# A change to a kernel

A Trainium2 kernel in raw Bass. Each change is traced through the code before it is run; then its result is given, and at the end why.

## The inputs

The reference program's inputs, by name, type and shape:

~~~text
x: float32 [6250, 512]
src: int32 [100000]
dst: int32 [100000]
L0_gnn_W_src: float32 [512, 512]
L0_gnn_b_src: float32 [512]
L0_gnn_W_dst: float32 [512, 512]
L0_gnn_b_dst: float32 [512]
L0_gnn_W_val: float32 [512, 512]
L0_gnn_b_val: float32 [512]
L0_gnn_attn_l: float32 [8, 64]
L0_gnn_attn_r: float32 [8, 64]
L0_ffn_Wr: float32 [512, 8]
L0_ffn_br: float32 [8]
L0_ffn_W1: float32 [8, 512, 256]
L0_ffn_b1: float32 [8, 256]
L0_ffn_W2: float32 [8, 256, 512]
L0_ffn_b2: float32 [8, 512]
~~~

## The kernel

This version passes the check below. Parts that the changes do not touch are left out, as marked.

~~~python
from contextlib import ExitStack
import concourse.bass as bass
from concourse import mybir
F32 = mybir.dt.float32
BF16 = mybir.dt.bfloat16
I32 = mybir.dt.int32
ALU = mybir.AluOpType
ACT = mybir.ActivationFunctionType
AX_X = mybir.AxisListType.X
RMAX = bass.bass_isa.ReduceOp.max
P = 128
N = 6250
E = 100000
D = 512
KC = D // P
H = 8
HD = D // H
NT = -(-N // P)
NLAST = N - (NT - 1) * P
ET = 784
EPAD = ET * P
# ... lines 22 to 30 stand in the diff
NX = 8
HID = 256
FT = NT + NX - 1
XROW = D + 2
# ... lines 35 to 41 stand in the diff
    def __call__(self, ins):
        ins.then_inc(self.sem, 1)
        self.n, self.made = self.n + 1, self.made + 1
        self.eng.wait_ge(self.sem, self.n)
def wait(eng, sem, value):
    if not isinstance(value, int) or value > 0:
        eng.wait_ge(sem, value)
def looped(eng, chain, first, last, body):
    per, base, before = (chain.per, chain.n, chain.made) if chain else (0, 0, 0)
    with eng.Fori(first, last) as k:
        if chain:
            chain.n = base + (k - first) * per
        body(k)
    if chain:
        assert chain.made - before == per
        chain.n = base + (last - first) * per
# ... lines 58 to 61 left out
        before = chain.made if chain else 0
# ... lines 63 to 73 left out
def carry_wait(dve, c):
    dve.tensor_scalar(c.junk[:, 0:1], c.junk[:, 1:2], 1.0, None, ALU.mult)
def tensors(nc, ctx, tag):
    sb = lambda name, shape, dt=F32: ctx.enter_context(nc.sbuf_tensor(f"{tag}_{name}", shape, dt))
    ps = lambda name, shape, dt=F32: ctx.enter_context(nc.psum_tensor(f"{tag}_ps_{name}", shape, dt))
    sem = lambda name: ctx.enter_context(nc.semaphore(f"{tag}_{name}"))
    return sb, ps, sem
def constants(nc, c):
    with ExitStack() as ctx:
# ... lines 83 to 86 left out
        def _(pool):
            pool.iota(c.lane_i[:, :], pattern=[[1, P]], base=0, channel_multiplier=0).then_inc(made, 1)
            pool.iota(c.part_i[:, :], pattern=[[0, 1]], base=0, channel_multiplier=1).then_inc(made, 1)
            pool.iota(c.step_i[:, :], pattern=[[P, SCH]], base=0, channel_multiplier=1).then_inc(made, 1)
            pool.iota(c.count_i[:, :], pattern=[[1, STEPS + 1]], base=0, channel_multiplier=0).then_inc(made, 1)
        @block.vector
        def _(dve):
# ... lines 94 to 102 left out
            link(dve.tensor_copy(c.part[:, :], c.part_i[:, :]))
            dve.tensor_scalar(c.ident[:, :], c.lane[:, :], c.part[:, 0:1], None, ALU.is_equal)
            dve.tensor_scalar(c.upper[:, :], c.lane[:, :], c.part[:, 0:1], None, ALU.is_gt)
def node_phase(nc, c, x, W_src, b_src, W_dst, b_dst, W_val, b_val, attn_l, attn_r, table):
    with ExitStack() as ctx:
        sb, ps, sem = tensors(nc, ctx, "nod")
# ... lines 109 to 121 left out
        row = sb("row", [P, 2, ROW])
        ps_t = [ps(f"t{i}", [P, D]) for i in range(2)]
        ps_v = [ps(f"v{i}", [P, D]) for i in range(2)]
        ps_e = [ps(f"e{i}", [P, 2 * H]) for i in range(2)]
        weights_in, weights_ready = sem("weights_in"), sem("weights_ready")
# ... lines 127 to 134 left out
        def _(sp):
# ... lines 136 to 138 left out
            for i, a in enumerate((attn_l, attn_r)):
                sp.dma_start(attn[:, i], a.rearrange("(o h) f -> o (h f)", o=1).broadcast_to([P, D])).then_inc(weights_in, 16)
            for i, b in enumerate((b_val, b_src, b_dst)):
                sp.dma_start(bias[:, i], b.rearrange("(o n) -> o n", o=1).broadcast_to([P, D])).then_inc(weights_in, 16)
            def load(i, r):
                wait(sp, xn_ready, i - 3)
                n = NLAST if isinstance(i, int) and i == NT - 1 else P
                sp.dma_start(xt[0:n, r], x[bass.ds(i * P, n), :]).then_inc(x_in[r], 16)
            def store(i, s):
                sp.wait_ge(row_ready, i + 1)
                sp.dma_start(table[bass.ds(i * P, P), :], row[:, s]).then_inc(row_out[s], 16)
# ... lines 150 to 159 left out
        def _(dve):
            link = Chain(dve, ordered)
            dve.wait_ge(weights_in, 16 * 8)
            for i in range(2):
                for k in range(KC):
                    link(dve.tensor_tensor(wlog[:, i, k], wlog[:, i, k], attn[:, i], ALU.mult))
                link(dve.tensor_tensor(bias[:, 1 + i], bias[:, 1 + i], attn[:, i], ALU.mult))
                for k in range(KC):
                    link(dve.tensor_reduce(wel[:, k, i], wlog[:, i, k].rearrange("p (h f) -> p h f", h=H), AX_X, ALU.add))
                ins = dve.tensor_reduce(bel[:, i], bias[:, 1 + i].rearrange("p (h f) -> p h f", h=H), AX_X, ALU.add)
                link(ins)
            dve.engine_nop().then_inc(weights_ready, 1)
            def normalise(i, r, turn):
                s = r % 2
                dve.wait_ge(x_in[r], 16 * (turn + 1))
# ... lines 175 to 180 left out
                wait(dve, transposed, i - 1)
                dve.tensor_scalar(xn[:, s], xt[:, r], mv[:, s, 0:1], rstd[:, s], ALU.subtract, ALU.mult).then_inc(xn_ready, 1)
            def evacuate(i, s, turn):
                dve.wait_ge(projected, i + 1)
                wait(dve, row_out[s], 16 * turn)
                link(dve.tensor_tensor(c.logit[:, bass.ds(i * 2 * H, 2 * H)], ps_e[s][:, :],
                                       bel[:, :, :].rearrange("p a h -> p (a h)"), ALU.add))
                dve.tensor_scalar(row[:, s, D:ROW], c.logit[:, bass.ds(i * 2 * H, H)], 1.0, None, ALU.mult)
                dve.tensor_tensor(row[:, s, 0:D], ps_v[s][:, :], bias[:, 0], ALU.add).then_inc(row_ready, 1)
            normalise(0, 0, 0)
            normalise(1, 1, 0)
            def step(i, r, k):
                if exists(i + 2):
                    normalise(i + 2, (r + 2) % 4, k + (r + 2) // 4)
                evacuate(i, r % 2, 2 * k + r // 2)
            tiles(dve, link, NT, 4, step)
        @block.scalar
        def _(act):
# ... lines 199 to 201 left out
            def copy(i, s):
                act.wait_ge(transposed, i + 1)
                wait(act, projected, i - 1)
# ... lines 205 to 215 left out
        def _(pe):
            def transpose(i, s):
                pe.wait_ge(xn_ready, i + 1)
                wait(pe, copied, i - 1)
                for k in range(KC):
                    ins = pe.transpose(ps_t[s][:, k * P:(k + 1) * P], xn[:, s, k * P:(k + 1) * P], c.ident[:, :])
                ins.then_inc(transposed, 1)
            def project(i, s):
                pe.wait_ge(copied, i + 1)
                wait(pe, row_ready, i - 1)
                for k in range(KC):
                    pe.matmul(ps_v[s][:, :], xT[:, s, k * P:(k + 1) * P], wval[:, k], start=k == 0, stop=k == KC - 1)
                for k in range(KC):
                    ins = pe.matmul(ps_e[s][:, :], xT[:, s, k * P:(k + 1) * P],
                                    wel[:, k].rearrange("p a h -> p (a h)"), start=k == 0, stop=k == KC - 1)
                ins.then_inc(projected, 1)
            pe.wait_ge(weights_ready, 1)
# ... lines 233 to 238 left out
def edge_phase(nc, c, src, dst, src_pad, dst_pad):
    with ExitStack() as ctx:
        sb, ps, sem = tensors(nc, ctx, "edg")
        pad = sb("pad", [1, 2, EPAD - E], I32)
        dst_i = sb("dst_i", [P, ET], I32)
# ... lines 244 to 246 left out
        last_i = sb("last_i", [P, NT], I32)
        last = sb("last", [P, NT])
        lcol_i = sb("lcol_i", [NT, 1], I32)
        lcol = sb("lcol", [NT, 1])
        block_of = sb("block_of", [P, SCH, 1])
        tile_f = sb("tile_f", [P, SCH])
        tile_i = sb("tile_i", [P, SCH], I32)
        rows_i = sb("rows_i", [P, 2, SCH, P], I32)
# ... lines 255 to 264 stand in the diff
        z2 = sb("z2", [P, NT, H])
        rest = sb("rest", [P, NT * 2 * H])
        ps_c = ps("c", [P, NT])
        ps_l = ps("l", [NT, 1])
        ps_b = ps("b", [1, 2, 512])
        ps_r = [ps(f"r{i}", [P, P]) for i in range(2)]
        pads_ready, padded, dst_in = sem("pads_ready"), sem("padded"), sem("dst_in")
        counted, summed, tiles_ready = sem("counted"), sem("summed"), sem("tiles_ready")
# ... lines 273 to 278 left out
        def _(sp):
            sp.dma_start(src_pad[0:E].rearrange("(a b) -> a b", b=800), src.rearrange("(a b) -> a b", b=800)).then_inc(padded, 16)
            sp.dma_start(dst_pad[0:E].rearrange("(a b) -> a b", b=800), dst.rearrange("(a b) -> a b", b=800)).then_inc(padded, 16)
            sp.wait_ge(pads_ready, 2)
            sp.dma_start(src_pad[E:EPAD].rearrange("(o n) -> o n", o=1), pad[:, 0]).then_inc(padded, 16)
            sp.dma_start(dst_pad[E:EPAD].rearrange("(o n) -> o n", o=1), pad[:, 1]).then_inc(padded, 16)
            sp.wait_ge(padded, 64)
            sp.dma_start(dst_i[:, :], dst_pad.rearrange("(p n) -> p n", p=P)).then_inc(dst_in, 16)
        @block.gpsimd
# ... lines 288 to 294 stand in the diff
            pool.wait_ge(tiles_ready, 1)
            for which, pad_rows in enumerate((src_pad, dst_pad)):
                for ch in range(SCH):
                    pool.indirect_dma_start(
                        out=rows_i[:, which, ch], out_offset=None, in_=pad_rows.rearrange("(t e) -> t e", e=P),
                        in_offset=bass.IndirectOffsetOnAxis(ap=tile_i[:, ch:ch + 1], axis=0)).then_inc(rows_in, 16)
            pool.wait_ge(rows_in, 16 * 2 * SCH)
        @block.vector
        def _(dve):
            link = Chain(dve, ordered)
            el = c.logit[:, :].rearrange("p (t a h) -> p t a h", a=2, h=H)
            link(dve.tensor_reduce(top[:, 0], el[:, :, 0].rearrange("p t h -> p h t"), AX_X, ALU.max))
# ... lines 307 to 314 stand in the diff
                end = float(P * (b + 1)) if b < NT - 1 else float(2 * FAR)
                link(dve.tensor_scalar(scratch[:, :], dst_f[:, :], end, 0.0, ALU.is_lt, ALU.add, accum_out=below[:, b]))
            dve.engine_nop().then_inc(counted, 1)
            dve.wait_ge(summed, 1)
            for n, ints, out, add in ((ps_c[:, :], last_i[:, :], last[:, :], c.count[:, 0:NT]),
                                      (ps_l[:, :], lcol_i[:, :], lcol[:, :], c.part[0:NT, 0:1])):
                link(dve.tensor_scalar(out, n, -1.0, 0.0, ALU.add, ALU.max))
                link(dve.tensor_copy(ints, out))
                link(dve.tensor_scalar(ints, ints, 7, None, ALU.arith_shift_right))
                link(dve.tensor_copy(out, ints))
                link(dve.tensor_tensor(out, out, add, ALU.add))
            for ch in range(SCH):
                link(dve.tensor_scalar(scratch[:, 0:NT], last[:, :], c.step[:, ch:ch + 1], 0.0, ALU.is_lt, ALU.add,
                                       accum_out=block_of[:, ch]))
            link(dve.tensor_tensor(tile_f[:, :], c.step[:, :], block_of[:, :, 0], ALU.subtract))
            link(dve.tensor_scalar(tile_f[:, :], tile_f[:, :], float(ET - 1), None, ALU.min))
            dve.tensor_copy(tile_i[:, :], tile_f[:, :]).then_inc(tiles_ready, 1)
            dve.tensor_scalar(passed[:, :], c.count[0:NT, :], lcol[:, 0:1], None, ALU.is_gt).then_inc(passed_ready, 1)
            dve.wait_ge(brow_done, 1)
            link(dve.tensor_copy(brow[:, 0:512], ps_b[:, 0, :]))
# ... lines 335 to 346 stand in the diff
            link(dve.scalar_tensor_tensor(shift, z[:, :, :], NEG_SLOPE, z[:, :, :], ALU.mult, ALU.max))
            link(dve.tensor_copy(rest[:, :], c.logit[:, :]))
            rests = rest[:, :].rearrange("p (t l) -> p t l", t=NT)
            parts = c.logit3[:, 0:NT * 6 * H].rearrange("p (t a l) -> p t a l", t=NT, a=3)
            dve.memset(c.logit3[:, NT * 6 * H:], 0.0)
            for part in range(3):
                link(dve.tensor_copy(parts[:, :, part], rests))
                if part < 2:
                    link(dve.tensor_tensor(rests, rests, parts[:, :, part], ALU.subtract))
            dve.wait_ge(rows_in, 16 * 2 * SCH)
            link(dve.tensor_copy(rows_f[:, :, :, :], rows_i[:, :, :, :]))
            link(dve.tensor_scalar(block_of[:, :, :], block_of[:, :, :], float(P), None, ALU.mult))
            for ch in range(SCH):
                ins = dve.tensor_scalar(rows_f[:, 1, ch], rows_f[:, 1, ch], block_of[:, ch], None, ALU.subtract)
            link(ins)
            dve.engine_nop().then_inc(rows_ready, 1)
            for n in range(2 * SCH):
                dve.wait_ge(turned, n + 1)
                out = c.step_src if n < SCH else c.step_dst
                ch = n % SCH
                dve.tensor_copy(out[:, ch * P:(ch + 1) * P], ps_r[n % 2][:, :]).then_inc(kept, 1)
        @block.tensor
        def _(pe):
            pe.wait_ge(counted, 1)
            pe.matmul(ps_c[:, :], c.ones[:, :], below[:, :, 0], start=True, stop=True)
            pe.matmul(ps_l[:, :], below[:, :, 0], c.ones[:, 0:1], start=True, stop=True).then_inc(summed, 1)
            pe.wait_ge(passed_ready, 1)
            pe.matmul(ps_b[:, 0, :], c.ones[0:NT, 0:1], passed[:, 0:512], start=True, stop=True)
            pe.matmul(ps_b[:, 1, 0:STEPS + 1 - 512], c.ones[0:NT, 0:1], passed[:, 512:STEPS + 1],
                      start=True, stop=True).then_inc(brow_done, 1)
            pe.wait_ge(rows_ready, 1)
            for n in range(2 * SCH):
                wait(pe, kept, n - 1)
                pe.transpose(ps_r[n % 2][:, :], rows_f[:, n // SCH, n % SCH], c.ident[:, :]).then_inc(turned, 1)
def message_phase(nc, c, table, sums):
    with ExitStack() as ctx:
        sb, ps, sem = tensors(nc, ctx, "msg")
        index = sb("index", [P, Q, G], I32)
        rows = sb("rows", [P, Q, G, ROW])
        lane16 = sb("lane16", [P, P], BF16)
        ident16 = sb("ident16", [P, P], BF16)
        hot16 = sb("hot16", [P, Q, G, P], BF16)
# ... lines 389 to 404 stand in the diff
        hot_ready, hot_turned, hot_copied = sem("hot_ready"), sem("hot_turned"), sem("hot_copied")
        er_ready, logits_ready, weights_ready = sem("er_ready"), sem("logits_ready"), sem("weights_ready")
        messages_ready, summed = sem("messages_ready"), sem("summed")
        widened, staged, first_part, parts_ready = sem("widened"), sem("staged"), sem("first_part"), sem("parts_ready")
        block_done, block_read, out_free = sem("block_done"), sem("block_read"), sem("out_free")
        block_out = [sem(f"block_out{i}") for i in range(2)]
        ordered, filled = sem("ordered"), sem("filled")
        block = ctx.enter_context(nc.Block())
        @block.sync
        def _(sp):
            sp.sem_inc(out_free, 2)
            def store(b, s, turn):
                sp.wait_ge(block_read, b + 1)
                sp.dma_start(sums[bass.ds(b * P, P), :], out[:, s * SUM:(s + 1) * SUM]).then_inc(block_out[s], 16)
                sp.wait_ge(block_out[s], 16 * (turn + 1))
# ... lines 420 to 425 left out
        def _(pool):
            pool.memset(junk[:, :], 0.0).then_inc(filled, 1)
            pool.wait_ge(filled, 1)
            def gather(g, q):
                pool.wait_ge(indexed, g + 1)
                pool.tensor_tensor(junk[:, q:q + 1], junk[:, Q:Q + 1], junk[:, Q:Q + 1], ALU.add).then_inc(filled, 1)
                for j in range(G):
                    pool.indirect_dma_start(
                        out=rows[:, q, j], out_offset=None, in_=table,
                        in_offset=bass.IndirectOffsetOnAxis(ap=index[:, q, j:j + 1], axis=0)).then_inc(gathered[q], 16)
            def one_pass(k):
                for q in range(Q):
# ... lines 438 to 444 stand in the diff
            dve.tensor_copy(ident16[:, :], c.ident[:, :])
            link(dve.tensor_copy(lane16[:, :], c.lane[:, :]))
            def hots(g, q):
                wait(dve, summed, g - Q + 1)
# ... lines 449 to 465 stand in the diff
                dve.tensor_tensor(parts[:, :, 2], less[:, b], parts[:, :, 1], ALU.subtract).then_inc(parts_ready, 1)
            def messages(g, q, b):
                dve.wait_ge(weights_ready, g + 1)
# ... lines 469 to 501 stand in the diff
                act.copy(hot[:, q], hot16[:, q]).then_inc(widened, 1)
            def copy_turned(g, b):
# ... lines 504 to 519 stand in the diff
            blocks_read = act.alloc_register("blocks_read")
# ... lines 521 to 530 stand in the diff
                            half = act.snap((b & 1) * SUM)
                            act.copy(out[:, bass.ds(half, D)], ps_sum[:, :])
                            act.copy(out[:, bass.ds(half + D, 3 * H)], ps_den[:, :]).then_inc(block_read, 1)
                            act.reg_add(blocks_read, blocks_read, 1)
                        with act.Else():
# ... lines 536 to 557 stand in the diff
        def _(pe):
            def turn(g, q, b):
                pe.wait_ge(hot_ready, g + 1)
                wait(pe, hot_copied, g - 1)
# ... lines 562 to 593 stand in the diff
                            if j == G - 1:
# ... lines 595 to 619 stand in the diff
    with ExitStack() as ctx:
        sb, ps, sem = tensors(nc, ctx, "upd")
        wr = sb("wr", [P, KC, NX])
        brb = sb("brb", [P, NX])
        agg = sb("agg", [P, 4, SUM])
        xt = sb("xt", [P, 4, D])
        den = sb("den", [P, 2, H])
        rst = sb("rst", [P, 2, D])
# ... lines 628 to 633 left out
        ps_t = [ps(f"t{i}", [P, D]) for i in range(2)]
        ps_r = [ps(f"r{i}", [P, NX]) for i in range(2)]
# ... lines 636 to 644 left out
        def _(sp):
            sp.dma_start(wr[:, :, :], Wr.rearrange("(k p) n -> p k n", p=P)).then_inc(weights_in, 16)
            sp.dma_start(brb[:, :], br.rearrange("(o n) -> o n", o=1).broadcast_to([P, NX])).then_inc(weights_in, 16)
            def load(i, r):
                wait(sp, added, i - 3)
                n = NLAST if isinstance(i, int) and i == NT - 1 else P
                sp.dma_start(agg[:, r], sums[bass.ds(i * P, P), :]).then_inc(tile_in[r], 16)
                sp.dma_start(xt[0:n, r], x[bass.ds(i * P, n), :]).then_inc(tile_in[r], 16)
            def store(i, s):
                sp.wait_ge(xn_ready, i + 1)
                sp.dma_start(x1_rows[bass.ds(i * P, P), :], row[:, s]).then_inc(row_out[s], 16)
# ... lines 656 to 665 left out
        def _(dve):
            link = Chain(dve, ordered)
            dve.wait_ge(weights_in, 32)
            def update(i, r, k):
                s, turn = r % 2, 2 * k + r // 2
                dve.wait_ge(tile_in[r], 32 * (k + 1))
                link(dve.tensor_reduce(den[:, s], agg[:, r, D:SUM].rearrange("p (a h) -> p h a", a=3), AX_X, ALU.add))
                link(dve.tensor_scalar(den[:, s], den[:, s], 1e-16, None, ALU.max))
                link(dve.reciprocal(den[:, s], den[:, s]))
                link(dve.tensor_tensor(rst[:, s].rearrange("p (h f) -> p h f", h=H),
                                       agg[:, r, 0:D].rearrange("p (h f) -> p h f", h=H),
                                       den[:, s].unsqueeze(2).broadcast_to([P, H, HD]), ALU.mult))
                wait(dve, row_out[s], 16 * turn)
                dve.tensor_tensor(row[:, s, 0:D], xt[:, r], rst[:, s], ALU.add).then_inc(added, 1)
# ... lines 680 to 683 left out
            def normalise(i, s):
# ... lines 685 to 687 left out
                wait(dve, transposed, i - 1)
                dve.tensor_scalar(xn[:, s], row[:, s, 0:D], mv[:, s, 0:1], row[:, s, D + 1:XROW],
                                  ALU.subtract, ALU.mult).then_inc(xn_ready, 1)
            def keep_routes(i, s):
                dve.wait_ge(routed, i + 1)
                dve.tensor_tensor(c.route[:, bass.ds(i * NX, NX)], ps_r[s][:, :], brb[:, :], ALU.add).then_inc(routes_read, 1)
# ... lines 694 to 704 left out
        def _(act):
# ... lines 706 to 708 left out
            def copy(i, s):
                act.wait_ge(transposed, i + 1)
                wait(act, routed, i - 1)
# ... lines 712 to 722 left out
        def _(pe):
            def transpose(i, s):
                pe.wait_ge(xn_ready, i + 1)
                wait(pe, copied, i - 1)
                for k in range(KC):
                    ins = pe.transpose(ps_t[s][:, k * P:(k + 1) * P], xn[:, s, k * P:(k + 1) * P], c.ident[:, :])
                ins.then_inc(transposed, 1)
            def route(i, s):
                pe.wait_ge(copied, i + 1)
                wait(pe, routes_read, i - 1)
                for k in range(KC):
                    ins = pe.matmul(ps_r[s][:, :], xT[:, s, k * P:(k + 1) * P], wr[:, k], start=k == 0, stop=k == KC - 1)
                ins.then_inc(routed, 1)
# ... lines 736 to 742 left out
def route_phase(nc, c):
    with ExitStack() as ctx:
        sb, ps, sem = tensors(nc, ctx, "rou")
# ... lines 746 to 753 left out
        tiles_i = sb("tiles_i", [P, NX], I32)
        cum = sb("cum", [P, NX])
        base = sb("base", [P, NX])
        slot = sb("slot", [P, NT])
        slot_i = sb("slot_i", [P, NT], I32)
        expert_f = sb("expert_f", [1, FT])
        node_i = sb("node_i", [P, NT], I32)
        node1 = sb("node1", [P, NT])
        row_i = sb("row_i", [P, NT], I32)
# ... lines 763 to 767 left out
        ps_in = ps("in", [P, NT * NX])
        ps_tot = ps("tot", [P, NT * NX])
        ps_list = ps("list", [P, FT])
# ... lines 771 to 774 left out
        def _(pool):
            pool.iota(node_i[:, :], pattern=[[P, NT]], base=1, channel_multiplier=1).then_inc(made, 1)
        @block.vector
        def _(dve):
# ... lines 779 to 781 left out
            dve.tensor_scalar(beyond[:, :], c.part[:, :], float(NLAST), None, ALU.is_ge)
            link(dve.tensor_scalar(rank8[:, :], c.lane[:, 0:NX], -1.0, float(NX), ALU.mult, ALU.add))
            link(dve.tensor_reduce(best[:, :], route, AX_X, ALU.max))
            link(dve.tensor_tensor(score[:, :, :], route, best[:, :].unsqueeze(2).broadcast_to([P, NT, NX]), ALU.is_equal))
            ranks = rank8[:, :].unsqueeze(1).broadcast_to([P, NT, NX])
            link(dve.tensor_tensor(score[:, :, :], score[:, :, :], ranks, ALU.mult))
            link(dve.tensor_reduce(best[:, :], score[:, :, :], AX_X, ALU.max))
            link(dve.tensor_tensor(chosen[:, :, :], ranks, best[:, :].unsqueeze(2).broadcast_to([P, NT, NX]), ALU.is_equal))
# ... lines 790 to 793 left out
            for e in range(NX):
                link(dve.tensor_tensor_scan(upto[:, :, e], tot[:, :, e], zeros[:, :], 0.0, ALU.add, ALU.add))
            link(dve.tensor_scalar(tiles[:, :], upto[:, NT - 1], float(P - 1), None, ALU.add))
# ... lines 797 to 799 left out
            link(dve.tensor_tensor_scan(cum[:, :], tiles[:, :], zeros[:, 0:NX], 0.0, ALU.add, ALU.add))
            link(dve.tensor_tensor(base[:, :], cum[:, :], tiles[:, :], ALU.subtract))
            link(dve.tensor_scalar(base[:, :], base[:, :], float(P), None, ALU.mult))
            link(dve.tensor_tensor(upto[:, :, :], upto[:, :, :], tot, ALU.subtract))
            link(dve.tensor_tensor(upto[:, :, :], upto[:, :, :], ps_in[:, :].rearrange("p (t e) -> p t e", e=NX), ALU.add))
            link(dve.tensor_tensor(upto[:, :, :], upto[:, :, :], base[:, :].unsqueeze(1).broadcast_to([P, NT, NX]), ALU.add))
            link(dve.tensor_tensor(upto[:, :, :], upto[:, :, :], chosen[:, :, :], ALU.mult))
            link(dve.tensor_reduce(slot[:, :], upto[:, :, :], AX_X, ALU.add))
            link(dve.tensor_scalar(beyond[:, :], beyond[:, :], float(FAR), None, ALU.mult))
            link(dve.tensor_tensor(slot[:, NT - 1:NT], slot[:, NT - 1:NT], beyond[:, :], ALU.add))
# ... lines 810 to 816 left out
            for t in range(NT):
                wait(dve, listed, t - 1)
                dve.tensor_scalar(value[:, t % 2], c.count[:, 0:FT], tile_of[:, t:t + 1], node1[:, t:t + 1],
                                  ALU.is_equal, ALU.mult)
                dve.tensor_scalar(place[:, t % 2], c.lane[:, :], row_of[:, t:t + 1], None, ALU.is_equal).then_inc(placed, 1)
            link(dve.memset(expert_f[:, :], 0.0))
            for e in range(NX):
                link(dve.scalar_tensor_tensor(expert_f[:, :], c.count[0:1, 0:FT], cum[0:1, e:e + 1], expert_f[:, :],
                                              ALU.is_ge, ALU.add))
            link(dve.tensor_scalar(expert_f[:, :], expert_f[:, :], float(NX - 1), None, ALU.min))
            link(dve.tensor_copy(c.expert[:, :], expert_f[:, :]))
            dve.wait_ge(listed, NT)
            link(dve.tensor_scalar(listed_f[:, 0], ps_list[:, :], 0.0, float(NT * P), ALU.is_equal, ALU.mult))
            link(dve.scalar_tensor_tensor(listed_f[:, 1], ps_list[:, :], -1.0, listed_f[:, 0], ALU.add, ALU.add))
# ... lines 831 to 840 left out
def ffn_phase(nc, c, x1_rows, W1, b1, W2, b2, y):
    R = 8
    HC = HID // P
    with ExitStack() as ctx:
        sb, ps, sem = tensors(nc, ctx, "ffn")
# ... lines 846 to 849 left out
        rows = sb("rows", [P, R, XROW])
# ... lines 851 to 855 left out
        ps_x = [ps(f"x{i}", [P, D]) for i in range(2)]
        ps_h = ps("h", [P, 2, HID])
        ps_t = ps("t", [P, 2, HID])
        ps_y = [ps(f"y{i}", [P, D]) for i in range(2)]
# ... lines 860 to 867 left out
        def _(sp):
            sp.dma_start(b1b[:, :], b1.rearrange("(o e) n -> o (e n)", o=1).broadcast_to([P, NX * HID])).then_inc(w_in, 16)
            sp.dma_start(b2b[:, :], b2.rearrange("(o e) n -> o (e n)", o=1).broadcast_to([P, NX * D])).then_inc(w_in, 16)
# ... lines 871 to 874 left out
        def _(pool):
            def gather(t):
                if t >= R:
                    pool.wait_ge(y_ready, t - R + 1)
                pool.indirect_dma_start(out=rows[:, t % R], out_offset=None, in_=x1_rows,
                                        in_offset=bass.IndirectOffsetOnAxis(ap=c.nodes[:, t:t + 1], axis=0)).then_inc(gathered[t % R], 16)
            for t in range(R):
                gather(t)
            for t in range(FT):
                pool.wait_ge(y_ready, t + 1)
                pool.indirect_dma_start(out=y, out_offset=bass.IndirectOffsetOnAxis(ap=c.nodes[:, t:t + 1], axis=0),
                                        in_=yo[:, t % 2], in_offset=None, bounds_check=N - 1,
                                        oob_is_err=False).then_inc(y_out[t % 2], 16)
                if t + R < FT:
                    gather(t + R)
# ... lines 890 to 892 left out
        def _(dve):
            link = Chain(dve, ordered)
            def normalise(t, r, turn):
                dve.wait_ge(gathered[r], 16 * (turn + 1))
                wait(dve, x_turned, t - 1)
                dve.tensor_scalar(xn[:, r % 2], rows[:, r, 0:D], rows[:, r, D:D + 1], rows[:, r, D + 1:XROW],
                                  ALU.subtract, ALU.mult).then_inc(xn_ready, 1)
            def hidden(t, s, e):
                dve.wait_ge(h_done, t + 1)
                wait(dve, h_turned, t - 1)
                dve.tensor_tensor(h[:, s], ps_h[:, s], b1b[:, bass.ds(e * HID, HID)], ALU.add).then_inc(h_ready, 1)
            def result(t, r, e, turn):
                s = r % 2
                dve.wait_ge(y_done, t + 1)
                wait(dve, y_out[s], 16 * turn)
                link(dve.tensor_tensor(yo[:, s], ps_y[s][:, :], b2b[:, bass.ds(e * D, D)], ALU.add))
                dve.tensor_tensor(yo[:, s], yo[:, s], rows[:, r, 0:D], ALU.add).then_inc(y_ready, 1)
            def expert(t):
                return dve.value_load(c.expert[0:1, bass.ds(t, 1)], min_val=0, max_val=NX - 1)
# ... lines 912 to 916 left out
            def step(t, r, k):
# ... lines 918 to 922 left out
                if exists(t + 1):
                    following = expert(t + 1)
                    hidden(t + 1, (r + 1) % 2, following)
                    if r < R - 1:
                        ahead[r + 1] = following
# ... lines 928 to 930 left out
        def _(act):
            def copy(t, s):
                act.wait_ge(x_turned, t + 1)
                wait(act, h_done, t - 1)
                act.copy(xT[:, s], ps_x[s][:, :]).then_inc(xT_ready, 1)
            def relu(t, s):
                act.wait_ge(h_turned, t + 1)
                wait(act, y_done, t - 1)
# ... lines 939 to 947 left out
        def _(pe):
            def turn_x(t, s):
                pe.wait_ge(xn_ready, t + 1)
                wait(pe, xT_ready, t - 1)
                for k in range(KC):
                    ins = pe.transpose(ps_x[s][:, k * P:(k + 1) * P], xn[:, s, k * P:(k + 1) * P], c.ident[:, :])
                ins.then_inc(x_turned, 1)
            def first(t, s, e):
                pe.wait_ge(xT_ready, t + 1)
                wait(pe, h_ready, t - 1)
                for k in range(KC):
                    ins = pe.matmul(ps_h[:, s], xT[:, s, k * P:(k + 1) * P], w1[:, k, bass.ds(e * HID, HID)],
                                    start=k == 0, stop=k == KC - 1)
                ins.then_inc(h_done, 1)
            def turn_h(t, s):
                pe.wait_ge(h_ready, t + 1)
                wait(pe, hT_ready, t - 1)
                for k in range(HC):
                    ins = pe.transpose(ps_t[:, s, k * P:(k + 1) * P], h[:, s, k * P:(k + 1) * P], c.ident[:, :])
                ins.then_inc(h_turned, 1)
            def second(t, s, e):
                pe.wait_ge(hT_ready, t + 1)
                wait(pe, y_ready, t - 1)
                for k in range(HC):
                    ins = pe.matmul(ps_y[s][:, :], hT[:, s, k * P:(k + 1) * P], w2[:, k, bass.ds(e * D, D)],
                                    start=k == 0, stop=k == HC - 1)
                ins.then_inc(y_done, 1)
            def expert(t):
                return pe.value_load(c.expert[0:1, bass.ds(t, 1)], min_val=0, max_val=NX - 1)
# ... lines 977 to 981 left out
            def step(t, r, k):
# ... lines 983 to 988 left out
                if exists(t + 1):
                    following = expert(t + 1)
                    first(t + 1, (r + 1) % 2, following)
                    if r < R - 1:
                        ahead[r + 1] = following
                second(t, r % 2, e)
            tiles(pe, None, FT, R, step)
class Shared:
    def __init__(self, nc, ctx):
        sb = lambda name, shape, dt=F32: ctx.enter_context(nc.sbuf_tensor(name, shape, dt))
        self.lane_i = sb("lane_i", [P, P], I32)
        self.part_i = sb("part_i", [P, 1], I32)
        self.step_i = sb("step_i", [P, SCH], I32)
        self.count_i = sb("count_i", [P, STEPS + 1], I32)
        self.lane = sb("lane", [P, P])
        self.part = sb("part", [P, 1])
        self.step = sb("step", [P, SCH])
        self.count = sb("count", [P, STEPS + 1])
        self.ones = sb("ones", [P, P])
        self.zeros_bf = sb("zeros_bf", [P, D], BF16)
        self.junk = sb("junk", [1, 2])
        self.eps = sb("eps", [P, 1])
        self.ident = sb("ident", [P, P])
        self.upper = sb("upper", [P, P])
        self.logit = sb("logit", [P, NT * 2 * H])
# ... lines 1014 to 1020 stand in the diff
def gnn_ffn(nc, x, src, dst, W_src, b_src, W_dst, b_dst, W_val, b_val, attn_l, attn_r, Wr, br, W1, b1, W2, b2, y):
    table = nc.dram_tensor("node_table", (NT * P, ROW), F32).ap()
    src_pad = nc.dram_tensor("src_pad", (EPAD,), I32).ap()
    dst_pad = nc.dram_tensor("dst_pad", (EPAD,), I32).ap()
    sums = nc.dram_tensor("sums", (NT * P, SUM), F32).ap()
    x1_rows = nc.dram_tensor("x1_rows", (NT * P, XROW), F32).ap()
    with ExitStack() as ctx:
        c = Shared(nc, ctx)
# ... lines 1029 to 1050 left out
~~~

## The check

Each version is built for the chip and then run in the instruction-level simulator with its race detector on. The run must end, and the outputs must be finite and agree with the reference within bounds. A version can fail by a data race, a semaphore race, a deadlock, NaN or inf, wrong values, a read of memory that it has not written, or a refusal by the build. The simulator fills memory that was never written with NaN and refuses most reads of bytes that still belong to an earlier tile.

## Change 1, to the kernel above

~~~diff
--- before.py
+++ after.py
@@ -22,9 +22,12 @@
 STEPS = ET + NT - 1
 G = 4
 NG = STEPS // G
-Q = 4
-PASS = G * Q
-NPASS = STEPS // PASS
+Q = 8
+WG = 4
+WORD = WG * G
+NWORD = STEPS // WORD
+NPASS = NG // Q
+S = 4
 SCH = 7
 ROW = D + H
 SUM = D + 3 * H
@@ -35,7 +38,7 @@
 NEG_SLOPE = 0.2
 LN_EPS = 1e-5
 FAR = 1 << 20
-assert STEPS == NPASS * PASS and SCH * P >= STEPS + 2 * G and EPAD >= E
+assert STEPS == NWORD * WORD and NG == NPASS * Q and SCH * P >= STEPS + Q * G and EPAD >= E
 class Chain:
     def __init__(self, eng, sem):
         self.eng, self.sem, self.n, self.made = eng, sem, 0, 0
@@ -255,10 +258,9 @@
         rows_f = sb("rows_f", [P, 2, SCH, P])
         passed = sb("passed", [NT, STEPS + 1])
         brow = sb("brow", [1, STEPS + 1])
-        bits = sb("bits", [1, 1, PASS])
-        bits_i = sb("bits_i", [1, PASS], I32)
-        flag = sb("flag", [1, NPASS, PASS])
-        word = sb("word", [1, NPASS])
+        bits = sb("bits", [1, 1, WORD])
+        flag = sb("flag", [1, NWORD, WORD])
+        word = sb("word", [1, NWORD])
         top = sb("top", [P, 2, H])
         gtop = sb("gtop", [P, 2, H])
         z = sb("z", [P, NT, H])
@@ -288,7 +290,6 @@
         def _(pool):
             pool.memset(pad[:, 0], 0).then_inc(pads_ready, 1)
             pool.memset(pad[:, 1], FAR).then_inc(pads_ready, 1)
-            pool.iota(bits_i[:, :], pattern=[[0, PASS]], base=0, channel_multiplier=0)
             pool.wait_ge(tops_ready, 2)
             pool.partition_all_reduce(gtop[:, :, :].rearrange("p a h -> p (a h)"),
                                       top[:, :, :].rearrange("p a h -> p (a h)"), P, RMAX).then_inc(tops_all, 1)
@@ -307,8 +308,8 @@
             link(dve.tensor_scalar(z[:, :, :], el[:, :, 0], -1.0, None, ALU.mult))
             dve.tensor_reduce(top[:, 1], z[:, :, :].rearrange("p t h -> p h t"), AX_X, ALU.max).then_inc(tops_ready, 2)
             dve.wait_ge(tops_ready, 2)
-            for j in range(PASS):
-                dve.memset(bits[:, :, j:j + 1], float(64 << j))
+            for j in range(WORD):
+                dve.memset(bits[:, :, j:j + 1], float(1 << j))
             dve.wait_ge(dst_in, 16)
             link(dve.tensor_copy(dst_f[:, :], dst_i[:, :]))
             for b in range(NT):
@@ -335,12 +336,10 @@
             link(dve.tensor_copy(brow[:, 512:STEPS + 1], ps_b[:, 1, 0:STEPS + 1 - 512]))
             flags = flag[:, :, :].rearrange("o a b -> o (a b)")
             link(dve.tensor_tensor(flags, brow[:, 1:STEPS + 1], brow[:, 0:STEPS], ALU.subtract))
-            link(dve.tensor_tensor(flag[:, :, :], flag[:, :, :], bits[:, :, :].broadcast_to([1, NPASS, PASS]), ALU.mult))
+            link(dve.tensor_tensor(flag[:, :, :], flag[:, :, :], bits[:, :, :].broadcast_to([1, NWORD, WORD]), ALU.mult))
             link(dve.tensor_reduce(word[:, :], flag[:, :, :], AX_X, ALU.add))
-            link(dve.tensor_tensor(word[:, :], word[:, :],
-                                   brow[:, 0:STEPS].rearrange("o (a b) -> o a b", b=PASS)[:, :, 0], ALU.add))
-            dve.memset(c.control[:, NPASS:NPASS + 1], 0)
-            link(dve.tensor_copy(c.control[:, 0:NPASS], word[:, :]))
+            dve.memset(c.control[:, NWORD:], 0)
+            link(dve.tensor_copy(c.control[:, 0:NWORD], word[:, :]))
             dve.wait_ge(tops_all, 1)
             shift = el[:, :, 0]
             link(dve.tensor_tensor(z[:, :, :], el[:, :, 1], gtop[:, 0:1].broadcast_to([P, NT, H]), ALU.add))
@@ -389,16 +388,16 @@
         hot = sb("hot", [P, Q, G, P])
         stage = sb("stage", [P, 2, G, 3, 2 * H], BF16)
         hotT = sb("hotT", [P, 2, G, P], BF16)
-        z = sb("z", [P, 2, G, H])
-        z2 = sb("z2", [P, 2, G, H])
-        weight = sb("weight", [P, 2, G, H])
-        weight3 = sb("weight3", [P, 2, G, 3, H], BF16)
-        less = sb("less", [P, 2, G, H])
+        z = sb("z", [P, S, G, H])
+        z2 = sb("z2", [P, S, G, H])
+        weight = sb("weight", [P, S, G, H])
+        weight3 = sb("weight3", [P, S, G, 3, H], BF16)
+        less = sb("less", [P, S, G, H])
         message = sb("message", [P, 2, G, D])
         out = sb("out", [P, 2 * SUM])
         junk = sb("junk", [1, Q + 1])
         ps_hot = [ps(f"hot{i}", [P, G, P], BF16) for i in range(2)]
-        ps_er = [ps(f"er{i}", [P, G, 2 * H]) for i in range(2)]
+        ps_er = [ps(f"er{i}", [P, G, 2 * H]) for i in range(S)]
         ps_sum = ps("sum", [P, D])
         ps_den = ps("den", [P, 3 * H])
         indexed, gathered = sem("indexed"), [sem(f"gathered{q}") for q in range(Q)]
@@ -438,7 +437,8 @@
                     gather(Q * k + q, q)
             one_pass(0)
             looped(pool, None, 1, NPASS, one_pass)
-            gather(NG, 0)
+            for g in range(NG, NG + 2):
+                gather(g, g % Q)
         @block.vector
         def _(dve):
             link = Chain(dve, ordered)
@@ -449,17 +449,18 @@
                 for j in range(G):
                     ins = dve.tensor_scalar(hot16[:, q, j], lane16[:, :], c.step_dst[:, bass.ds(g * G + j, 1)], None, ALU.is_equal)
                 ins.then_inc(hot_ready, 1)
-            def logits(g, q, b, turn):
+            def logits(g, q, turn):
                 dve.wait_ge(er_ready, g + 1)
                 dve.wait_ge(gathered[q], 16 * G * (turn + 1))
-                wait(dve, weights_ready, g - 1)
+                wait(dve, weights_ready, g - S + 1)
+                b = q % S
                 link(dve.tensor_tensor(z[:, b], rows[:, q, :, D:ROW], ps_er[b][:, :, H:], ALU.add))
                 link(dve.scalar_tensor_tensor(z[:, b], z[:, b], NEG_SLOPE, z[:, b], ALU.mult, ALU.max))
                 link(dve.tensor_tensor(z[:, b], z[:, b], ps_er[b][:, :, 0:H], ALU.subtract))
                 dve.tensor_scalar(z2[:, b], z[:, b], 0.0, None, ALU.min).then_inc(logits_ready, 1)
             def split(g, b):
                 dve.wait_ge(first_part, g + 1)
-                wait(dve, summed, g - 1)
+                wait(dve, summed, g - S + 1)
                 parts = weight3[:, b]
                 dve.tensor_tensor(parts[:, :, 1], weight[:, b], parts[:, :, 0], ALU.subtract)
                 link(dve.tensor_tensor(less[:, b], weight[:, b], parts[:, :, 0], ALU.subtract))
@@ -469,33 +470,34 @@
                 wait(dve, summed, g - 1)
                 dve.tensor_tensor(message[:, b].rearrange("p g (h f) -> p g h f", h=H),
                                   rows[:, q, :, 0:D].rearrange("p g (h f) -> p g h f", h=H),
-                                  weight[:, b].unsqueeze(3).broadcast_to([P, G, H, HD]), ALU.mult).then_inc(messages_ready, 1)
+                                  weight[:, q % S].unsqueeze(3).broadcast_to([P, G, H, HD]), ALU.mult).then_inc(messages_ready, 1)
             def indices(g, q):
                 wait(dve, messages_ready, g - Q + 1)
                 wait(dve, filled, g - Q + 2 if not isinstance(g, int) or g >= Q else 0)
                 dve.tensor_scalar(index[:, q], c.step_src[:, bass.ds(g * G, G)], 0.0, None, ALU.add).then_inc(indexed, 1)
             for g in range(Q):
                 indices(g, g)
-            for g in range(3):
+            for g in range(6):
                 hots(g, g)
-            logits(0, 0, 0, 0)
+            logits(0, 0, 0)
+            logits(1, 1, 0)
             split(0, 0)
             def one_pass(k):
                 for q in range(Q):
                     g = Q * k + q
                     messages(g, q, q % 2)
                     indices(g + Q, q)
-                    logits(g + 1, (q + 1) % Q, (q + 1) % 2, k + (q + 1) // Q)
-                    hots(g + 3, (q + 3) % Q)
-                    split(g + 1, (q + 1) % 2)
+                    logits(g + 2, (q + 2) % Q, k + (q + 2) // Q)
+                    hots(g + 6, (q + 6) % Q)
+                    split(g + 1, (q + 1) % S)
             made = link.made
             one_pass(0)
             link.per = link.made - made
             looped(dve, link, 1, NPASS, one_pass)
         @block.scalar
         def _(act):
-            def control(k):
-                return act.value_load(c.control[0:1, bass.ds(k, 1)], min_val=0, max_val=(1 << 22) - 1)
+            def control(w):
+                return act.value_load(c.control[0:1, bass.ds(w, 1)], min_val=0, max_val=(1 << WORD) - 1)
             def widen(g, q):
                 act.wait_ge(hot_ready, g + 1)
                 wait(act, summed, g - Q + 1)
@@ -504,16 +506,16 @@
                 act.wait_ge(hot_turned, g + 1)
                 wait(act, er_ready, g - 1)
                 act.copy(hotT[:, b], ps_hot[b][:, :, :]).then_inc(hot_copied, 1)
-            def stage_blocks(g, b, word, q):
+            def stage_blocks(g, b, word, w):
                 wait(act, er_ready, g - 1)
                 for j in range(G):
                     at = act.snap(row_at).with_bounds(min_val=0, max_val=NT * 6 * H)
                     ins = act.copy(stage[:, b, j].rearrange("p a l -> p (a l)"), c.logit3[:, bass.ds(at, 6 * H)])
-                    act.reg_add(row_at, row_at, ((word >> (6 + q * G + j)) & 1) * (6 * H))
+                    act.reg_add(row_at, row_at, ((word >> (w * G + j)) & 1) * (6 * H))
                 ins.then_inc(staged, 1)
             def exp(g, b):
                 act.wait_ge(logits_ready, g + 1)
-                wait(act, summed, g - 1)
+                wait(act, summed, g - S + 1)
                 act.activation(weight[:, b], z2[:, b], ACT.Exp).then_inc(weights_ready, 1)
                 act.wait_ge(weights_ready, g + 1)
                 act.copy(weight3[:, b, :, 0], weight[:, b]).then_inc(first_part, 1)
@@ -521,10 +523,10 @@
             act.reg_mov(blocks_read, 0)
             row_at = act.alloc_register("row_at")
             act.reg_mov(row_at, 0)
-            def evacuate(word, q):
-                with act.If(((word >> (6 + q * G)) & (2 ** G - 1)) != 0):
-                    for s in range(q * G, q * G + G):
-                        with act.If(((word >> (6 + s)) & 1) == 1):
+            def evacuate(word, w):
+                with act.If(((word >> (w * G)) & (2 ** G - 1)) != 0):
+                    for s in range(w * G, w * G + G):
+                        with act.If(((word >> s) & 1) == 1):
                             b = act.snap(blocks_read)
                             act.wait_ge(block_done, b + 1)
                             act.wait_ge(out_free, b + 1)
@@ -536,22 +538,22 @@
                             pass
                 with act.Else():
                     pass
-            word = control(0)
-            for g in range(3):
+            words = [control(0), control(1)]
+            for g in range(5):
                 widen(g, g)
                 copy_turned(g, g % 2)
-                stage_blocks(g, g % 2, word, g)
+                stage_blocks(g, g % 2, words[g // WG], g % WG)
             exp(0, 0)
+            exp(1, 1)
             def one_pass(k):
-                word = control(k)
-                following = control(k + 1)
+                words = [control(Q // WG * k + w) for w in range(Q // WG + 2)]
                 for q in range(Q):
                     g = Q * k + q
-                    exp(g + 1, (q + 1) % 2)
-                    evacuate(word, q)
-                    widen(g + 3, (q + 3) % Q)
-                    copy_turned(g + 3, (q + 1) % 2)
-                    stage_blocks(g + 3, (q + 1) % 2, word if q == 0 else following, (q + 3) % Q)
+                    exp(g + 2, (q + 2) % S)
+                    widen(g + 5, (q + 5) % Q)
+                    evacuate(words[q // WG], q % WG)
+                    copy_turned(g + 5, (q + 1) % 2)
+                    stage_blocks(g + 5, (q + 1) % 2, words[(q + 5) // WG], (q + 5) % WG)
             one_pass(0)
             looped(act, None, 1, NPASS, one_pass)
         @block.tensor
@@ -562,32 +564,33 @@
                 for j in range(G):
                     ins = pe.transpose(ps_hot[b][:, j], hot16[:, q, j], ident16[:, :])
                 ins.then_inc(hot_turned, 1)
-            def spread(g, b):
+            def spread(g, b, e):
                 pe.wait_ge(hot_copied, g + 1)
                 pe.wait_ge(staged, g + 1)
-                wait(pe, logits_ready, g - 1)
+                wait(pe, logits_ready, g - S + 1)
                 for j in range(G):
                     for part in range(3):
-                        ins = pe.matmul(ps_er[b][:, j], hotT[:, b, j], stage[:, b, j, part], start=part == 0, stop=part == 2)
+                        ins = pe.matmul(ps_er[e][:, j], hotT[:, b, j], stage[:, b, j, part], start=part == 0, stop=part == 2)
                 ins.then_inc(er_ready, 1)
             def open_block():
                 pe.matmul(ps_sum[:, :], c.zeros_bf[:, 0:P], c.zeros_bf[:, :], start=True, stop=True, skip_group_check=True)
                 return pe.matmul(ps_den[:, :], c.zeros_bf[:, 0:P], c.zeros_bf[:, 0:3 * H], start=True, stop=True,
                                  skip_group_check=True)
-            def step_products(q, b, j):
-                pe.matmul(ps_sum[:, :], hot[:, q, j], message[:, b, j], start=False, stop=True, skip_group_check=True)
-                return pe.matmul(ps_den[:, :], hot16[:, q, j], weight3[:, b, j].rearrange("p a h -> p (a h)"),
+            def step_products(q, j):
+                pe.matmul(ps_sum[:, :], hot[:, q, j], message[:, q % 2, j], start=False, stop=True, skip_group_check=True)
+                return pe.matmul(ps_den[:, :], hot16[:, q, j], weight3[:, q % S, j].rearrange("p a h -> p (a h)"),
                                  start=False, stop=True, skip_group_check=True)
             blocks_summed = pe.alloc_register("blocks_summed")
             pe.reg_mov(blocks_summed, 0)
-            def accumulate(g, q, b, word):
+            def accumulate(g, q):
+                word = pe.snap(word_now)
                 pe.wait_ge(widened, g + 1)
                 pe.wait_ge(parts_ready, g + 1)
                 pe.wait_ge(messages_ready, g + 1)
-                with pe.If(((word >> (6 + q * G)) & (2 ** G - 1)) != 0):
+                with pe.If(((word >> (q % WG * G)) & (2 ** G - 1)) != 0):
                     for j in range(G):
-                        with pe.If(((word >> (6 + q * G + j)) & 1) == 1):
-                            step_products(q, b, j).then_inc(block_done, 1)
+                        with pe.If(((word >> (q % WG * G + j)) & 1) == 1):
+                            step_products(q, j).then_inc(block_done, 1)
                             n = pe.snap(blocks_summed)
                             pe.wait_ge(block_read, n + 1)
                             ins = open_block()
@@ -595,25 +598,30 @@
                                 ins.then_inc(summed, 1)
                             pe.reg_add(blocks_summed, blocks_summed, 1)
                         with pe.Else():
-                            ins = step_products(q, b, j)
+                            ins = step_products(q, j)
                             if j == G - 1:
                                 ins.then_inc(summed, 1)
                 with pe.Else():
                     for j in range(G):
-                        ins = step_products(q, b, j)
+                        ins = step_products(q, j)
                     ins.then_inc(summed, 1)
+            def load_word(w):
+                pe.reg_mov(word_now, pe.value_load(c.control[0:1, bass.ds(w, 1)], min_val=0, max_val=(1 << WORD) - 1))
+            word_now = pe.alloc_register("word_now")
+            load_word(0)
             open_block()
-            for g in range(2):
-                turn(g, g, g)
-                spread(g, g)
-            turn(2, 2, 0)
+            for g in range(S):
+                turn(g, g, g % 2)
+                spread(g, g % 2, g)
+            turn(S, S, S % 2)
             def one_pass(k):
-                word = pe.value_load(c.control[0:1, bass.ds(k, 1)], min_val=0, max_val=(1 << 22) - 1)
                 for q in range(Q):
                     g = Q * k + q
-                    accumulate(g, q, q % 2, word)
-                    spread(g + 2, q % 2)
-                    turn(g + 3, (q + 3) % Q, (q + 1) % 2)
+                    accumulate(g, q)
+                    if q % WG == WG - 1:
+                        load_word(Q // WG * k + q // WG + 1)
+                    spread(g + S, q % 2, q % S)
+                    turn(g + S + 1, (q + S + 1) % Q, (q + S + 1) % 2)
             one_pass(0)
             looped(pe, None, 1, NPASS, one_pass)
 def node_update_phase(nc, c, x, sums, x1_rows, Wr, br):
@@ -1014,7 +1022,7 @@
         self.logit3 = sb("logit3", [P, (NT + 1) * 3 * 2 * H], BF16)
         self.step_src = sb("step_src", [P, SCH * P], I32)
         self.step_dst = sb("step_dst", [P, SCH * P])
-        self.control = sb("control", [1, NPASS + 1], I32)
+        self.control = sb("control", [1, NWORD + 2], I32)
         self.route = sb("route", [P, NT * NX])
         self.nodes = sb("nodes", [P, FT], I32)
         self.expert = sb("expert", [1, FT], I32)
~~~

### Trace

1. Diff by hunk.
 - Constants: Q 4→8; WG=4, WORD=16, NWORD, NPASS=NG//Q, S=4. The assert changes.
 - `bits_i` and its Pool iota go. `bits`, `flag` and `word` are now written with WORD and NWORD, and the weights become `1 << j`.
 - The word sum loses the added `brow`. `c.control` gets NWORD+2 entries.
 - `z`, `z2`, `weight`, `weight3`, `less` and `ps_er` go from 2 to S slots; `rows`, `hot`, `hot16` and `index` grow with Q.
 - Pool makes two trailing gathers.
 - DVE: `logits` runs two groups ahead, `hots` six.
 - ACT: four words per pass, `exp` two ahead, `widen`, `copy_turned` and `stage_blocks` five ahead.
 - PE: a `word_now` register, `spread` four ahead, `turn` five ahead.

2. Constants. NT=49, STEPS=784+48=832, NG=208, NWORD=52, NPASS=26. 52·16=832 and 26·8=208. SCH·P=896 ≥ 832+32=864. The largest columns read are 215·4+3=863 in `step_src` and 213·4+3=855 in `step_dst`. The transposes in the edge phase write all 896 columns. The assert and the bounds hold.

3. Control words. Can a sum exceed what the load allows? The flags are 0 or 1 and the weights run 1..32768, so a word is at most 65535, exact in fp32 and equal to `(1 << WORD) - 1`. `c.control[:, NWORD:]` zeroes entries 52 and 53. At k=25, ACT loads 50..53 and PE's last `load_word` is 2·25+1+1=52. Every entry read is written. The dropped `brow` term occupied the low six bits; no reader takes those bits, because `row_at` is a running register. Group 4w+i reads bits 4i..4i+3 in `stage_blocks`, `evacuate` and `accumulate`. For q=7 `stage_blocks` uses `words[3]`, w=0, which is group 8k+12 in word 2k+3: right.

4. The PE register. Could `word` go stale? `word = pe.snap(word_now)` is taken in each `accumulate`, and `load_word` follows q=3 and q=7 with 2k+1 and 2k+2. Word 0 is loaded before the first trip. `word_now` is allocated before `load_word` is called. Each group sees its own word.

5. Space. PSUM: hot 2, er 4, sum 1, den 1 make 8 tensors, each within 2 KiB, so 8 banks at one bank each. `ps_sum` alone is a full bank. Phases release theirs through their `ExitStack`, and the printed `Shared` tensors are SBUF. Eight fit exactly. In SBUF, `rows` is 66560 bytes, `hot` 16384, `message` 16384, `hot16` 8192; the message phase is near 118 KB and the shared part below 30 KB, against 208 KiB usable. It fits.

6. Slots of the ACT/DVE ring. Is `weight[b]` overwritten while `messages` still reads it? `exp(g)` has `wait(act, summed, g - S + 1)`, so group g-4 is summed; PE summed it only after `messages_ready` and `parts_ready` for g-4, so both DVE readers are done. The same wait covers `weight3[..., 0]`, and `split` carries its own for parts 1 and 2. `z2[b]`: `logits` waits `weights_ready >= g-3`, so exp(g-4) has read it. The slot is q%4 = g%4, because 8 is a multiple of 4. `less` and `z` are used on DVE alone, with links between. Closed.

7. `ps_er[e]`: `spread(g+4)` uses q%4 and waits `logits_ready >= g+1+1`, the call's g+4-3+... recomputed: g+4-S+1 = g+1. That means logits 0..g have finished, and the old holder is g. Closed by `wait(pe, logits_ready, g - S + 1)`. `hotT` and `stage` keep two slots: for g+5, ACT waits `er_ready >= g+4`, so spread(g+3), the old holder, is done. `ps_hot`: turn(g+5) waits `hot_copied >= g+4`, so copy g+3 is done.

8. The Q ring. `hots(g+6)` waits `summed >= g-1`, the old holder being g-2: done, its `turn`, its `widen` and its products included, since the PE completes matmuls in order and `accumulate` waited `widened`. `widen(g+5)` waits `summed >= g-2`, holder g-3: done. `message[b]` waits `summed >= g-1`, holder g-2: done. `rows[q]`: `indices(g+8)` waits `messages_ready >= g+1`, and the Pool gather waits `indexed`. `gathered(g)` was waited in `logits(g)` earlier on DVE, so the old DMA has also read `index` and no second gather on `gathered[q]` is in flight.

9. Deadlock, prologue. ACT handles groups 0..4; copy 4 needs `hot_turned` 5, that is turn(4), which follows spread(3). spread(3) needs `hot_copied` 4, `staged` 4 and `logits_ready` 0. Those come first. DVE logits(0), logits(1) need `er_ready` 1 and 2; then exp(0) gives split(0) its `first_part`, and exp(1) follows.

10. Trip g=0. DVE messages(0) needs exp(0); logits(2) needs `er_ready` 3, met in the prologue. ACT exp(2) takes that; widen(5) takes `hot_ready` 6 from the prologue. PE accumulate(0) needs split(0) and messages(0). If a flag is set, PE waits `block_read`; ACT reaches evacuate(0) after exp(2) and widen(5), neither of which needs accumulate(0). Then spread(4), turn(5), and ACT's copy(5). Nothing closes a cycle.

11. Trip in the middle. PE g needs DVE messages(g) and split(g), from DVE trips g and g-1. DVE g needs exp(g+1) at most, from ACT trip g-1, spread(g+2) from PE trip g-2 and `summed` g-1, from PE trip g-2. ACT g needs logits(g+2) from DVE trip g, then PE trip g through `evacuate` and turn(g+5). turn(g+5) needs `hot_ready` g+6 from DVE trip g-1; spread(g+4) needs `staged` g+5 from ACT trip g-1. All edges descend.

12. Last trip, g=207. logits(209,1,26) waits `gathered[1] >= 64·27`; slot 1 has 26 looped gathers and gather(209), so 27. logits(208) likewise on slot 0. `indexed` 210 is met. indices(215) waits `filled >= 209`: the memset plus gathers 0..207 give 209. copy(212) needs turn(212), issued in PE's last trip. The extra groups use zero control words, and `row_at` tops out at 2352, leaving 48 columns inside logit3's 2400, which the memset fills. Their values stay finite and are not accumulated.

13. Link accounting. `link.per` is measured over pass 0, and every pass makes the same calls. The removed Pool iota wrote `bits_i`, which no printed line reads, and incremented nothing.

14. Weighing. No fault was found. The riskiest new access is `exp(g)` overwriting `weight[b]` while `messages` and `split` may read it; `wait(act, summed, g - S + 1)` closes it through PE's waits. The remaining doubt is the register budget of ACT with four live words, on which the Trainium skill does not say, and the exact fill of PSUM. The forecast is a pass.

Verdict before the run: it passes the check (chance of passing: 84 in 100).

### Result

The version passed the check.

## Why change 1 passed

A near version failed with a data race:

~~~text
PsumBankConflict: PSUM bank conflict (core 0): DVE READ(msg_ps_er) and the earlier PE WRITE(msg_ps_er) both use PSUM bank 2, partitions 0-31, and nothing orders them: the earlier instruction is PE instruction #672 and engine DVE is only synchronized with PE instructions through #624.
Prior Instruction I-6004 :  PE Matmult out=[dt.float32@msg_ps_er_set+240:[[256, 128], [1, 16]]] in=[dt.bfloat16@msg_stage_set+368:[[384, 128], [1, 16]], dt.bfloat16@msg_hotT_set+896:[[1024, 128], [1, 128]]] start_tensor_calc=False stop_tensor_calc=True tile_size=(128, 128) tile_position=(0, 0)  update:S[msg_er_ready]++1
[cut]
~~~

From that version to this one:

~~~diff
--- before.py
+++ after.py
@@ -398,5 +398,5 @@
         junk = sb("junk", [1, Q + 1])
         ps_hot = [ps(f"hot{i}", [P, G, P], BF16) for i in range(2)]
-        ps_er = ps("er", [P, S, G, 2 * H])
+        ps_er = [ps(f"er{i}", [P, G, 2 * H]) for i in range(S)]
         ps_sum = ps("sum", [P, D])
         ps_den = ps("den", [P, 3 * H])
@@ -455,7 +455,7 @@
                 wait(dve, weights_ready, g - S + 1)
                 b = q % S
-                link(dve.tensor_tensor(z[:, b], rows[:, q, :, D:ROW], ps_er[:, b, :, H:], ALU.add))
+                link(dve.tensor_tensor(z[:, b], rows[:, q, :, D:ROW], ps_er[b][:, :, H:], ALU.add))
                 link(dve.scalar_tensor_tensor(z[:, b], z[:, b], NEG_SLOPE, z[:, b], ALU.mult, ALU.max))
-                link(dve.tensor_tensor(z[:, b], z[:, b], ps_er[:, b, :, 0:H], ALU.subtract))
+                link(dve.tensor_tensor(z[:, b], z[:, b], ps_er[b][:, :, 0:H], ALU.subtract))
                 dve.tensor_scalar(z2[:, b], z[:, b], 0.0, None, ALU.min).then_inc(logits_ready, 1)
             def split(g, b):
@@ -571,5 +571,5 @@
                 for j in range(G):
                     for part in range(3):
-                        ins = pe.matmul(ps_er[:, e, j], hotT[:, b, j], stage[:, b, j, part], start=part == 0, stop=part == 2)
+                        ins = pe.matmul(ps_er[e][:, j], hotT[:, b, j], stage[:, b, j, part], start=part == 0, stop=part == 2)
                 ins.then_inc(er_ready, 1)
             def open_block():
@@ -584,8 +584,8 @@
             pe.reg_mov(blocks_summed, 0)
             def accumulate(g, q):
+                word = pe.snap(word_now)
                 pe.wait_ge(widened, g + 1)
                 pe.wait_ge(parts_ready, g + 1)
                 pe.wait_ge(messages_ready, g + 1)
-                word = pe.snap(word_now)
                 with pe.If(((word >> (q % WG * G)) & (2 ** G - 1)) != 0):
                     for j in range(G):
~~~

The easiest place to break is the PE running up to four groups ahead of DVE on the er results. Of DVE's reads of `ps_er`, `spread` waits directly through `wait(pe, logits_ready, g - S + 1)`, which by itself protects the slot four groups back and no other. In the prologue spread(3) waits for `logits_ready` 0, and its waits on `hot_copied` and `staged` do not depend on logits(0), so it can run while DVE runs logits(0).

That is safe because `ps_er = [ps(f"er{i}", [P, G, 2 * H]) for i in range(S)]` gives each slot its own tensor; with `hot`, `sum` and `den` they make eight, one per PSUM bank.

The near version used one tensor, `ps("er", [P, S, G, 2 * H])`: 4·4·16 fp32 are 1024 bytes, half a bank for all four slots. The message names a PE write at offset 240 = 3·64 + 3·16, slot 3, j = 3, carrying the `er_ready` increment. The other side is a DVE read of `msg_ps_er` in bank 2, ordered only through PE #624. #672 is 48 later, which fits three groups of 12 matmuls and 4 transposes: likely spread(3) against logits(0), whose slots share no bytes.

The deciding rule is in the message, and the Trainium skill's PSUM page agrees: two engines collide by bank and 32-partition quadrant, not by address.

The trace in hindsight. The forecast was right. Step 5 (eight tensors, "one bank each") and step 7 (the wait for the old holder) together decide it, but no step says that a neighbouring slot in one bank would conflict, and step 14 puts the main risk at `exp`.

Step 7: "logits_ready >= g+1+1" is false; g+4-S+1 is g+1, as the step itself then corrects.

Step 11: "All edges descend" is false. PE trip g waits `block_read` from ACT trip g, which waits `block_done` and turn(g+5) from PE trip g; the order inside the trips prevents a cycle, as step 10 shows for the first.

The pass settles the doubts about ACT's registers and the PSUM fit for the build and simulator; a chip was not run.

To carry over. When a change lets the PE run more groups ahead into a ring of PSUM slots, check for each slot both the wait on its old reader and that slots read and written with nothing ordering them lie in different banks or 32-partition quadrants.
